# A change to a kernel

A Trainium2 kernel in Tile for eight cores. Each change is traced through the code before it is run; then its result is given, and at the end why.

## The reference

~~~python
import numpy as np
import jax
import jax.numpy as jnp
def _softmax(x, axis=-1):
    return jax.nn.softmax(x, axis=axis)
def _gelu(x):
    return jax.nn.gelu(x, approximate=True)
def _silu(x):
    return jax.nn.silu(x)
def _sigmoid(x):
    return jax.nn.sigmoid(x)
def _layernorm(x, axis=-1, eps=1e-5):
    m = jnp.mean(x, axis=axis, keepdims=True)
    v = jnp.var(x, axis=axis, keepdims=True)
    return (x - m) / jnp.sqrt(v + eps)
def _scatter_add(tgt, idx, src, axis=0):
    return tgt.at[idx].add(src)
def _segment_sum(src, seg, n):
    return jax.ops.segment_sum(src, seg, n)
kernel_name = 'mk_conv_preact_d2_conv_nchw512_fcde54'
def setup_float32(seed: int = 0):
    np.random.seed(seed)
    _w = jnp.asarray
    def _rec_inputs():
        import jax
        import jax.numpy as jnp
        _gk = jax.random.key(0)
        x = -0.0002928 + 1 * jax.random.normal(jax.random.fold_in(_gk, 1), (8, 512, 32, 32), jnp.float32)
        return x
    x = _rec_inputs()
    def _L0_conv_setup():
        import jax, jax.numpy as jnp
        import numpy as np
        N_GROUPS = 32
        N_HEADS = 8
        GN_EPS = 1e-05
        key = jax.random.key(0)
        k1, k2, k3 = jax.random.split(key, 3)
        B, C, H, W = (8, 512, 32, 32)
        x = jax.random.normal(k1, (B, C, H, W), dtype=jnp.float32)
        gn_w = jnp.ones((C,), dtype=jnp.float32)
        gn_b = jnp.zeros((C,), dtype=jnp.float32)
        qkv_w = jax.random.normal(k2, (3 * C, C), dtype=jnp.float32) * 0.02
        qkv_b = jnp.zeros((3 * C,), dtype=jnp.float32)
        proj_w = jax.random.normal(k3, (C, C), dtype=jnp.float32) * 0.02
        proj_b = jnp.zeros((C,), dtype=jnp.float32)
        return {'x': x, 'gn_w': gn_w, 'gn_b': gn_b, 'qkv_w': qkv_w, 'qkv_b': qkv_b, 'proj_w': proj_w, 'proj_b': proj_b}
    _L0_conv_all = _L0_conv_setup()
    _L0_conv_in = {k: v for k, v in _L0_conv_all.items() if k in ('gn_w', 'gn_b', 'qkv_w', 'qkv_b', 'proj_w', 'proj_b', )}
    del _L0_conv_all
    def _L1_conv_setup():
        import jax, jax.numpy as jnp
        import numpy as np
        B, C, H, W = (4, 512, 32, 32)
        HEADS = 8
        EPS = 1e-05
        key = jax.random.key(0)
        ks = jax.random.split(key, 9)
        s = 1.0 / np.sqrt(C)
        return {'x': jax.random.normal(ks[0], (B, C, H, W), dtype=jnp.float32), 'w_q': jax.random.normal(ks[1], (C, C), dtype=jnp.float32) * s, 'w_k': jax.random.normal(ks[2], (C, C), dtype=jnp.float32) * s, 'w_v': jax.random.normal(ks[3], (C, C), dtype=jnp.float32) * s, 'w_head': jax.random.normal(ks[4], (HEADS, HEADS), dtype=jnp.float32) * (1.0 / np.sqrt(HEADS)), 'in_gamma': jnp.ones((HEADS,), dtype=jnp.float32) + 0.1 * jax.random.normal(ks[5], (HEADS,), dtype=jnp.float32), 'in_beta': 0.1 * jax.random.normal(ks[6], (HEADS,), dtype=jnp.float32), 'w_proj': jax.random.normal(ks[7], (C, C), dtype=jnp.float32) * s, 'b_proj': 0.02 * jax.random.normal(ks[8], (C,), dtype=jnp.float32)}
    _L1_conv_all = _L1_conv_setup()
    _L1_conv_in = {k: v for k, v in _L1_conv_all.items() if k in ('w_q', 'w_k', 'w_v', 'w_head', 'in_gamma', 'in_beta', 'w_proj', 'b_proj', )}
    del _L1_conv_all
    return {
        "x": x,
        "L0_conv_gn_w": _L0_conv_in["gn_w"],
        "L0_conv_gn_b": _L0_conv_in["gn_b"],
        "L0_conv_qkv_w": _L0_conv_in["qkv_w"],
        "L0_conv_qkv_b": _L0_conv_in["qkv_b"],
        "L0_conv_proj_w": _L0_conv_in["proj_w"],
        "L0_conv_proj_b": _L0_conv_in["proj_b"],
        "L1_conv_w_q": _L1_conv_in["w_q"],
        "L1_conv_w_k": _L1_conv_in["w_k"],
        "L1_conv_w_v": _L1_conv_in["w_v"],
        "L1_conv_w_head": _L1_conv_in["w_head"],
        "L1_conv_in_gamma": _L1_conv_in["in_gamma"],
        "L1_conv_in_beta": _L1_conv_in["in_beta"],
        "L1_conv_w_proj": _L1_conv_in["w_proj"],
        "L1_conv_b_proj": _L1_conv_in["b_proj"],
    }
def reference_float32(x, L0_conv_gn_w, L0_conv_gn_b, L0_conv_qkv_w, L0_conv_qkv_b, L0_conv_proj_w, L0_conv_proj_b, L1_conv_w_q, L1_conv_w_k, L1_conv_w_v, L1_conv_w_head, L1_conv_in_gamma, L1_conv_in_beta, L1_conv_w_proj, L1_conv_b_proj):
    import jax
    import jax.numpy as jnp
    def _L0_conv_ref(x, gn_w, gn_b, qkv_w, qkv_b, proj_w, proj_b):
        import jax, jax.numpy as jnp
        import numpy as np
        N_GROUPS = 32
        N_HEADS = 8
        GN_EPS = 1e-05
        b, c, h, w = x.shape
        t = h * w
        xf = x.reshape(b, c, t)
        xg = xf.reshape(b, N_GROUPS, c // N_GROUPS * t)
        mean = jnp.mean(xg, axis=-1, keepdims=True)
        var = jnp.var(xg, axis=-1, keepdims=True)
        normed = ((xg - mean) * jax.lax.rsqrt(var + GN_EPS)).reshape(b, c, t)
        normed = normed * gn_w[None, :, None] + gn_b[None, :, None]
        qkv = jnp.einsum('oc,bct->bot', qkv_w, normed) + qkv_b[None, :, None]
        q, k, v = jnp.split(qkv, 3, axis=1)
        ch = c // N_HEADS
        scale = 1.0 / np.sqrt(np.sqrt(ch)).astype(np.float32)
        q = (q * scale).reshape(b * N_HEADS, ch, t)
        k = (k * scale).reshape(b * N_HEADS, ch, t)
        v = v.reshape(b * N_HEADS, ch, t)
        weight = jnp.einsum('bct,bcs->bts', q, k)
        weight = jax.nn.softmax(weight.astype(jnp.float32), axis=-1).astype(q.dtype)
        a = jnp.einsum('bts,bcs->bct', weight, v).reshape(b, c, t)
        out = jnp.einsum('oc,bct->bot', proj_w, xf + a) + proj_b[None, :, None]
        return out.reshape(b, -1, h, w)
    def _L1_conv_ref(x, w_q, w_k, w_v, w_head, in_gamma, in_beta, w_proj, b_proj):
        import jax, jax.numpy as jnp
        import numpy as np
        B, C, H, W = (4, 512, 32, 32)
        HEADS = 8
        EPS = 1e-05
        b, c, h, w = x.shape
        heads = w_head.shape[0]
        hd = c // heads
        t = h * w
        scale = hd ** (-0.5)
        xf = x.reshape(b, c, t)
        q = jnp.einsum('oc,bct->bot', w_q, xf).reshape(b, heads, hd, t)
        k = jnp.einsum('oc,bct->bot', w_k, xf).reshape(b, heads, hd, t)
        v = jnp.einsum('oc,bct->bot', w_v, xf).reshape(b, heads, hd, t)
        attn = jnp.einsum('bhdq,bhdT->bhqT', q, k) * scale
        attn = jnp.einsum('gh,bhqT->bgqT', w_head, attn)
        attn = jax.nn.softmax(attn, axis=-1)
        mean = jnp.mean(attn, axis=(-2, -1), keepdims=True)
        var = jnp.var(attn, axis=(-2, -1), keepdims=True)
        attn = (attn - mean) / jnp.sqrt(var + EPS)
        attn = attn * in_gamma[None, :, None, None] + in_beta[None, :, None, None]
        out = jnp.einsum('bhqT,bhdT->bhqd', attn, v)
        out = out.reshape(b, t, c)
        out = out @ w_proj.T + b_proj
        return out.transpose(0, 2, 1).reshape(b, c, h, w)
    def _gn(v, G=32, eps=1e-5):
        B_, C_, H_, W_ = v.shape
        g = v.reshape(B_, G, C_ // G, H_, W_)
        m = jnp.mean(g, axis=(2, 3, 4), keepdims=True)
        s = jnp.var(g, axis=(2, 3, 4), keepdims=True)
        return ((g - m) / jnp.sqrt(s + eps)).reshape(v.shape)
    def _ln_c(v, eps=1e-6):
        m = jnp.mean(v, axis=1, keepdims=True)
        s = jnp.var(v, axis=1, keepdims=True)
        return (v - m) / jnp.sqrt(s + eps)
    def _ln_t(v, eps=1e-5):
        m = jnp.mean(v, axis=-1, keepdims=True)
        s = jnp.var(v, axis=-1, keepdims=True)
        return (v - m) / jnp.sqrt(s + eps)
    def _to_tokens(v):
        B_, C_, H_, W_ = v.shape
        return v.reshape(B_, C_, H_ * W_).transpose(0, 2, 1)
    def _from_tokens(t, like):
        B_, C_, H_, W_ = like.shape
        return t.transpose(0, 2, 1).reshape(B_, C_, H_, W_)
    x = x + _L0_conv_ref(_gn(x), L0_conv_gn_w, L0_conv_gn_b, L0_conv_qkv_w, L0_conv_qkv_b, L0_conv_proj_w, L0_conv_proj_b)
    x = x + _L1_conv_ref(_gn(x), L1_conv_w_q, L1_conv_w_k, L1_conv_w_v, L1_conv_w_head, L1_conv_in_gamma, L1_conv_in_beta, L1_conv_w_proj, L1_conv_b_proj)
    return x
def setup_inputs():
    return {k: jnp.asarray(v).astype(jnp.bfloat16) for k, v in setup_float32(0).items()}
def reference(**inputs):
    out = reference_float32(**{k: v.astype(jnp.float32) for k, v in inputs.items()})
    return jax.tree.map(lambda v: v.astype(jnp.bfloat16), out)
~~~

## The kernel

This version passes the check below. Parts that the changes do not touch are left out, as marked.

~~~python
from concourse import bass, mybir
from concourse.libnrt import PhysicalAddress, get_dma_mask_from_physical, logical_to_physical_core_id
F32 = mybir.dt.float32
BF = mybir.dt.bfloat16
ACTF = mybir.ActivationFunctionType
ALU = mybir.AluOpType
AX = mybir.AxisListType
Z_LO = 2.0**-40
Z_HI = 2.0**40
ALL_OK = 128.0 * 128.0
PE = mybir.EngineType.PE
POOL = mybir.EngineType.Pool
P = 128
C = 512
T = 1024
H = 8
D = 64
CT = C // P
TT = T // P
def input_shard_spec():
    return {}
def kernel(tc, ins, outs):
    nc = tc.nc
    out = outs[0]
    x_d = ins["x"].rearrange("b (ct p) h w -> p (b ct) (h w)", p=P)
    const = tc.sbuf_pool(name="const", bufs=1)
    keep = tc.sbuf_pool(name="keep", bufs=1)
    with const as const:
        with keep as keep, tc.manual_schedule(engines={PE}):
            tiles = _body(tc, nc, ins, out, x_d, const, keep)
        _exact(tc, nc, ins, out, x_d, tiles)
def _body(tc, nc, ins, out, x_d, const, keep):
    mm = nc.tensor.matmul
    dve = nc.vector
    act = nc.scalar
    pool = nc.gpsimd
    ps_cm = tc.psum_pool(name="ps", bufs=1)
    psum = ps_cm.__enter__()
    ring = [psum.tile([P, 1024], F32, name=f"ring{i}") for i in range(3)]
    turn = [0]
    def big():
        turn[0] += 1
        return ring[turn[0] % 3]
    def small(shape, dtype=F32, name="small"):
        return psum.tile(shape, dtype, name=name, tag="small", bufs=2)
    l0_cm = tc.sbuf_pool(name="l0", bufs=1)
    l0 = l0_cm.__enter__()
    x_sb = l0.tile([P, CT, T], BF, name="x_sb")
    pid = nc.sync.partition_id()
    for ct in range(CT):
        nc.sync.dma_start(out=x_sb[:, ct, :], in_=x_d[:, bass.ds(pid * CT + ct, 1), :].rearrange("p o t -> p (o t)"))
    qkvT = l0.tile([P, CT, 3 * C], BF, name="qkvT")
    wq = ins["L0_conv_qkv_w"]
    for o, n in ((0, 128), (512, 128), (1024, 512), (640, 384), (128, 384)):
        nc.sync.dma_start_transpose(out=qkvT[:, :, o : o + n], in_=wq[o : o + n, :])
    pjT = l0.tile([P, CT, C], BF, name="pjT")
    nc.sync.dma_start_transpose(out=pjT[:], in_=ins["L0_conv_proj_w"][:, :])
    w1T = []
    for k in ("L1_conv_w_q", "L1_conv_w_k", "L1_conv_w_v", "L1_conv_w_proj"):
        t = keep.tile([P, CT, C], BF, name="T" + k, tag=f"w1T{len(w1T)}")
        nc.sync.dma_start_transpose(out=t[:], in_=ins[k][:, :])
        w1T.append(t)
    cols_raw = const.tile([P, 28], BF, name="cols_raw")
    cols = const.tile([P, 28], F32, name="cols")
    col = {}
    off = 0
    for k, n in (("L0_conv_gn_w", CT), ("L0_conv_gn_b", CT), ("L0_conv_qkv_b", 12), ("L0_conv_proj_b", CT),
                 ("L1_conv_b_proj", CT)):
        nc.scalar.dma_start(out=cols_raw[:, off : off + n], in_=ins[k].rearrange("(n p) -> p n", p=P))
        col[k] = cols[:, off : off + n]
        off += n
    rows_raw = const.tile([P, 2, H], BF, name="rows_raw")
    rows = const.tile([P, 2, H], F32, name="rows")
# ... lines 74 to 78 left out
    wcol_raw = const.tile([P, H], BF, name="wcol_raw")
    for h in range(H):
        src = ins["L1_conv_w_head"][:, h : h + 1].rearrange("g o -> o g").broadcast_to([16, H])
        nc.scalar.dma_start(out=wcol_raw[16 * h : 16 * h + 16, :], in_=src)
    def spin(n, src):
        ps = small([P, 512], name="spin")
        for _ in range(n):
            mm(ps[:], src[:, 0:P], src[:, 0:512], start=True, stop=True)
    gmat = const.tile([P, 8, 16], F32, name="gmat")
    pool.memset(gmat[:], 1.0 / 16.0)
# ... lines 89 to 93 left out
    neg_half = const.tile([P, 4], F32, name="neg_half")
    pool.memset(neg_half[:], -0.5)
    ident = const.tile([P, P], BF, name="ident")
# ... lines 97 to 99 left out
    ones_f = const.tile([P, P], F32, name="ones_f")
    pool.memset(ones_f[:], 1.0)
    ones_b = const.tile([P, 1], BF, name="ones_b")
    pool.memset(ones_b[:], 1.0)
    def rpow(o):
        n = o.shape[-1]
        pool.tensor_tensor(out=o, in0=o, in1=neg_half[:, 0:n], op=ALU.pow)
    def group_sums(mv, ct):
        m, v = mv[:, ct, 0:1], mv[:, ct, 1:2]
        dve.scalar_tensor_tensor(out=v, in0=m, scalar=m, in1=v, op0=ALU.mult, op1=ALU.add)
    def group_mm(mv, ct):
        ps = small([P, 2], name="gn_ps")
        mm(ps[:], gmat2, mv[:, ct, :], start=True, stop=True)
        return ps
    bst = keep.tile([P, CT, 2, 6], F32, name="bst")
    mv0 = keep.tile([P, CT, 2], F32, name="mv0")
    nv0 = keep.tile([P, CT], F32, name="nv0")
    g0 = keep.tile([P, CT], F32, name="g0")
    rr0 = keep.tile([P, CT, 2], F32, name="rr0")
    ab0 = keep.tile([P, CT, 3], F32, name="ab0")
    xn = l0.tile([P, CT, T], BF, name="xn")
    x1 = l0.tile([P, CT, T], BF, name="x1")
# ... lines 122 to 127 left out
        ps = group_mm(mv0, ct)
# ... lines 129 to 148 left out
    dmod = const.tile([P, 16], F32, name="dmod")
    dve.tensor_reduce(out=dmod[:], in_=ident[:].rearrange("p (h q) -> p q h", q=16), axis=AX.X, op=ALU.add)
    wi = const.tile([P, H, 16], BF, name="wi")
    dve.tensor_tensor(out=wi[:], in0=wcol_raw[:].unsqueeze(2).broadcast_to([P, H, 16]),
                      in1=dmod[:].unsqueeze(1).broadcast_to([P, H, 16]), op=ALU.mult)
    evac_rr = [0]
    def copy_any(o, i):
        evac_rr[0] += 1
        if evac_rr[0] % 8 in (1, 4, 6):
            act.copy(out=o, in_=i)
        else:
            dve.tensor_copy(o, i)
    qT = l0.tile([P, CT, T], BF, name="qT")
    kT = l0.tile([P, CT, T], BF, name="kT")
    v1 = l0.tile([P, TT, H, D + 1], BF, name="v1")
    pool.memset(v1[:, :, :, D : D + 1], 1.0)
    def qk_piece(dst, off, hp, th):
        ps = small([P, 512], name="qk_ps")
        o = off + hp
        for ct in range(CT):
            mm(ps[:], qkvT[:, ct, o * P : o * P + P], xn[:, ct, th * 512 : th * 512 + 512],
               start=ct == 0, stop=ct == CT - 1)
        dve.tensor_scalar(out=dst[:, hp, th * 512 : th * 512 + 512], in0=ps[:], scalar1=qkvb[:, o : o + 1],
                          scalar2=None, op0=ALU.add)
    def v_piece(dst, xin, w, woff, tt, eng):
        ps = small([P, 512], name="v_ps")
        for ct in range(CT):
            mm(ps[:], xin[:, ct, tt * P : tt * P + P], w[:, ct, woff : woff + 512],
               start=ct == 0, stop=ct == CT - 1)
        o = dst[:, tt, :, 0:D]
        i = ps[:].rearrange("p (h d) -> p h d", d=D)
        if eng == 0:
            act.copy(out=o, in_=i)
        else:
            dve.tensor_copy(o, i)
    def wave(jobs, xin, evac, between=()):
        pss = [big() for _ in jobs]
        for ct in range(CT):
            for (w, o), ps in zip(jobs, pss):
                for th in range(2):
                    mm(ps[:, th * 512 : th * 512 + 512], w[:, ct, o : o + P], xin[:, ct, th * 512 : th * 512 + 512],
                       start=ct == 0, stop=ct == CT - 1)
            if ct < len(between):
                between[ct]()
        for i, ps in enumerate(pss):
            evac(i, ps)
    def evac_qk0(i, ps):
        dst, o = ((qT, 0), (kT, 4))[i]
        for th in range(2):
            sl = slice(th * 512, th * 512 + 512)
            if i == 0:
                dve.tensor_scalar(out=dst[:, 0, sl], in0=ps[:, sl], scalar1=qkvb[:, o : o + 1], scalar2=None, op0=ALU.add)
            else:
                act.activation(dst[:, 0, sl], ps[:, sl], ACTF.Identity, bias=qkvb[:, o : o + 1], scale=1.0)
    spin(9, x_sb[:, 3, :])
    wave([(qkvT, 0), (qkvT, 512)], xn, evac_qk0)
    a_nat = l0.tile([P, TT, C], BF, name="a_nat")
    rall = keep.tile([P, 2, H, TT], F32, name="rall")
    rall0 = rall[:, 0]
    y0 = l0.tile([P, CT, T], BF, name="y0")
    xp = keep.tile([P, CT, T], BF, name="xp")
    bst1 = keep.tile([P, CT, 2, 6], F32, name="bst1")
    def a_transpose(tb):
        ps = small([P, CT, P], BF, name="at_ps")
        for ct in range(CT):
            nc.tensor.transpose(ps[:, ct, :], a_nat[:, tb, ct * P : ct * P + P], ident[:])
        dve.tensor_tensor(out=y0[:, :, tb * P : tb * P + P], in0=ps[:], in1=x1[:, :, tb * P : tb * P + P], op=ALU.add)
    def proj0(ot, th):
        ps = small([P, 512], name="pj_ps")
        sl = slice(th * 512, th * 512 + 512)
        for ct in range(CT):
            mm(ps[:], pjT[:, ct, ot * P : ot * P + P], y0[:, ct, sl], start=ct == 0, stop=ct == CT - 1)
        dve.scalar_tensor_tensor(out=xp[:, ot, sl], in0=ps[:], scalar=pb0[:, ot : ot + 1], in1=x_sb[:, ot, sl],
                                 op0=ALU.add, op1=ALU.add)
        dve.bn_stats(out=bst1[:, ot, th, :], in_=xp[:, ot, sl])
    fillers = {}
    def add_filler(g, t, fn, *args):
        fillers.setdefault((g, t), []).append(lambda: fn(*args))
    for tt in range(TT):
        add_filler(0, tt // 2, v_piece, v1, xn, qkvT, 2 * C, tt, 1)
    for hp in range(1, 4):
        add_filler(hp - 1, 1, qk_piece, kT, 4, hp, 0)
        add_filler(hp - 1, 2, qk_piece, kT, 4, hp, 1)
        add_filler(hp - 1, 3, qk_piece, qT, 0, hp, 0)
        add_filler(hp + 2, 1, qk_piece, qT, 0, hp, 1)
    for i in range(4):
        add_filler(5 + (i + 1) // 4, (i + 1) % 4, a_transpose, i)
        add_filler(6 + (2 * i + 1) // 4, (2 * i + 1) % 4, proj0, i, 0)
    ep_cm = tc.sbuf_pool(name="ep0", bufs=3)
    ep = ep_cm.__enter__()
    groups = [(qh, hp) for qh in range(2) for hp in range(4)]
    def av0_piece(state, k):
        e, qh, hp = state["e"], state["qh"], state["hp"]
        hh, qb = k // 4, k % 4
        h = 2 * hp + hh
        if qb == 0:
            state["po"] = small([P, 4, D + 1], name="av_ps")
        po = state["po"]
        for t in range(TT):
            mm(po[:, qb, :], e[:, t, hh, qb * P : qb * P + P], v1[:, t, h, :], start=t == 0, stop=t == TT - 1)
        if qb == 3:
            r = rall0[:, h, qh * 4 : qh * 4 + 4]
# ... lines 251 to 254 left out
    for gi, (qh, hp) in enumerate(groups):
        e = ep.tile([P, TT, 2, 512], BF, name="e0")
        for pr2 in range(4):
            pss = [big(), big()]
            for j in range(2):
                t = 2 * pr2 + j
                for hh in range(2):
                    pr = slice(64 * hh, 64 * hh + 64)
                    mm(pss[j][:, hh * 512 : hh * 512 + 512], kT[pr, hp, t * P : t * P + P],
                       qT[pr, hp, qh * 512 : qh * 512 + 512], start=True, stop=True)
                act.activation(e[:, t, :, :].rearrange("p a b -> p (a b)"), pss[j][:], ACTF.Exp, scale=0.125)
            if gi > 0 and (gi > 1 or pr2 > 0):
                for _ in range(2):
                    avq.pop(0)()
            for fn in fillers.get((gi, pr2), ()):
                fn()
        st = dict(e=e, qh=qh, hp=hp)
        avq += [lambda st=st, k=k: av0_piece(st, k) for k in range(TT)]
    for fn in avq:
        fn()
    for tb in range(4, 8):
        a_transpose(tb)
    mv1 = keep.tile([P, CT, 2], F32, name="mv1")
    mr1 = keep.tile([P, CT, 4], F32, name="mr1")
    sx = keep.tile([P, CT], BF, name="sx")
    dsx = keep.tile([P, CT], F32, name="dsx")
# ... lines 281 to 283 left out
    def gn1_head(ot):
        dve.bn_aggr(out=mv1[:, ot, :], in_=bst1[:, ot, :, :])
        group_sums(mv1, ot)
    def gn1_var(ot):
        ps = group_mm(mv1, ot)
        m, r, b, nv = (mr1[:, ot, k : k + 1] for k in range(4))
        dve.tensor_copy(m, ps[:, 0:1])
        dve.scalar_tensor_tensor(out=nv, in0=m, scalar=m, in1=ps[:, 1:2], op0=ALU.mult, op1=ALU.subtract)
        dve.tensor_scalar(out=r, in0=nv, scalar1=-1.0, scalar2=eps, op0=ALU.mult, op1=ALU.add)
        rpow(r)
    def gn1_apply(ot):
        m, r, b, nv = (mr1[:, ot, k : k + 1] for k in range(4))
        dve.scalar_tensor_tensor(out=b, in0=m, scalar=-1.0, in1=r, op0=ALU.mult, op1=ALU.mult)
        if ot % 2:
            dve.tensor_scalar(out=x2[:, ot, :], in0=xp[:, ot, :], scalar1=r, scalar2=b, op0=ALU.mult, op1=ALU.add)
        else:
            act.activation(x2[:, ot, :], xp[:, ot, :], ACTF.Identity, bias=b, scale=r)
    x2 = keep.tile([P, CT, T], BF, name="x2", tag="x2o")
    for ot in range(4):
# ... lines 303 to 310 left out
    spin(2, w1T[0][:, 0, :])
    gn1_apply(2)
    gn1_apply(3)
    ep_cm.__exit__(None, None, None)
    l0_cm.__exit__(None, None, None)
    l1 = l1_cm.__enter__()
    q2 = l1.tile([P, CT, T], BF, name="q2")
    k2 = l1.tile([P, CT, T], BF, name="k2")
    v2 = l1.tile([P, TT, H, D + 1], BF, name="v2")
    pool.memset(v2[:, :, :, D : D + 1], 1.0)
    s_keep = l1.tile([P, 4, 8, T], BF, name="s_keep")
    rall1 = rall[:, 1]
    okm = keep.tile([P, 2 * H * TT], F32, name="okm")
    okc = keep.tile([P, 1], F32, name="okc")
    oks = keep.tile([P, 1], F32, name="oks")
    oka = keep.tile([P, 8], F32, name="oka")
    pool.memset(oka[:], ALL_OK)
    bad = const.tile([P, 1], mybir.dt.int32, name="bad")
    sqall = keep.tile([P, H, 8], F32, name="sqall")
    sp_cm = tc.sbuf_pool(name="sp", bufs=2)
    sp = sp_cm.__enter__()
    sn_cm = tc.sbuf_pool(name="sn", bufs=4)
    sn = sn_cm.__enter__()
    ep1_cm = tc.sbuf_pool(name="ep1", bufs=2)
    ep1 = ep1_cm.__enter__()
    s_of = {}
    nats = {}
    def s_piece(r, hp, th, on_act=False):
        if r not in s_of:
            s_of[r] = s_keep[:, r] if r < 4 else sp.tile([P, 8, T], BF, name="s_tmp")
        if th == 0:
            nats[r, hp] = sn.tile([P, 2, T], BF, name="s_nat")
        nat = nats[r, hp]
        ps = big()
        sl = slice(th * 512, th * 512 + 512)
        for hh in range(2):
            pr = slice(64 * hh, 64 * hh + 64)
            mm(ps[:, hh * 512 : hh * 512 + 512], q2[pr, hp, r::8], k2[pr, hp, sl], start=True, stop=True)
        src = ps[:].rearrange("p (a b) -> p a b", a=2)
        if on_act:
            act.copy(out=nat[:, :, sl], in_=src)
        else:
            dve.tensor_copy(nat[:, :, sl], src)
        if th == 1:
            for hh in range(2):
                h = 2 * hp + hh
                nc.sync.dma_start(out=s_of[r][16 * h : 16 * h + 16, :, :], in_=nat[:, hh, :])
    def w1(*js):
        def evac(i, ps):
            dst, _, j = js[i]
            if dst is q2:
                act.copy(out=dst[:, j, :], in_=ps[:])
            else:
                dve.tensor_copy(dst[:, j, :], ps[:])
        wave([(w1T[w], j * P) for _, w, j in js], x2, evac)
    v2_ps = {}
    def v2_half(tt):
        j = tt % 2
        if j == 0:
            v2_ps[0] = big()
        ps = v2_ps[0]
        for ct in range(CT):
            mm(ps[:, j * 512 : j * 512 + 512], x2[:, ct, tt * P : tt * P + P], w1T[2][:, ct, :],
               start=ct == 0, stop=ct == CT - 1)
        if j == 1:
            o = v2[:, tt - 1 : tt + 1, :, 0:D]
            i = ps[:].rearrange("p (t h d) -> p t h d", t=2, d=D)
            if tt % 4 == 1:
                act.copy(out=o, in_=i)
            else:
                dve.tensor_copy(o, i)
    w1((k2, 1, 0), (q2, 0, 0), (k2, 1, 1))
    w1((q2, 0, 1))
    s_piece(4, 0, 0)
    w1((k2, 1, 2))
    s_piece(4, 0, 1)
    w1((q2, 0, 2))
    s_piece(4, 1, 0)
    w1((k2, 1, 3))
    s_piece(4, 1, 1)
    w1((q2, 0, 3))
    for tt in range(TT):
        s_piece(4 + tt // 4, 2 * (1 - tt // 4) + tt % 4 // 2, tt % 2, tt % 2 == 0)
        v2_half(tt)
    wpT = w1T[3]
    vs = keep.tile([P, H], F32, name="vs")
    def vsum_piece():
        dve.tensor_tensor(out=dsx[:], in0=mv1[:, :, 0], in1=mr1[:, :, 1], op=ALU.mult)
        dve.tensor_tensor(out=dsx[:], in0=dsx[:], in1=mr1[:, :, 2], op=ALU.add)
        dve.tensor_scalar(out=sx[:], in0=dsx[:], scalar1=float(T), scalar2=None, op0=ALU.mult)
        ps = big()
        for hh in range(2):
            for g in range(H):
                for ct in range(CT):
                    mm(ps[64 * hh : 64 * hh + 64, g : g + 1], w1T[2][:, ct, g * D : g * D + D], sx[:, ct : ct + 1],
                       start=ct == 0, stop=ct == CT - 1)
        dve.tensor_copy(vs[:], ps[:, 0:H])
    def residual_bias():
        for ct in range(CT):
            pool.tensor_scalar(out=xp[:, ct, :], in0=xp[:, ct, :], scalar1=pb1[:, ct : ct + 1], scalar2=None, op0=ALU.add)
    o_nat = keep.tile([P, H, 8, D], BF, name="o_nat", tag="x2o")
    def mix_piece(e, r, grp, tp):
        ps = big()
        psv = ps[:].rearrange("p (t g lo hi) -> p t g lo hi", t=2, g=4, hi=8)
        for t in range(2):
            for hi in range(8):
                mm(psv[:, t, :, :, hi], s_of[r][:, hi, (2 * tp + t) * P : (2 * tp + t) * P + P],
                   wi[:, 4 * grp : 4 * grp + 4, :], start=True, stop=True)
        act.activation(e[:, 2 * tp : 2 * tp + 2, :, :].rearrange("p t g q -> p (t g q)"), ps[:], ACTF.Exp, scale=0.125)
    def sq_piece(e, e2, tp, eng):
        s = slice(2 * tp, 2 * tp + 2)
        eng.tensor_tensor(out=e2[:, s], in0=e[:, s], in1=e[:, s], op=ALU.mult)
    def av1(st, g):
        if "po" not in st:
            st["po"] = small([P, 4, D + 2], name="av1_ps")
        for t in range(TT):
            mm(st["po"][:, g, 0 : D + 1], st["e"][:, t, g, :], v2[:, t, 4 * st["grp"] + g, :], start=t == 0, stop=t == TT - 1)
    def sq1(st, gl):
        po = st["po"]
        for g in gl:
            for t in range(TT):
                mm(po[:, g, D + 1 : D + 2], st["e2"][:, t, g, :], ones_b[:], start=t == 0, stop=t == TT - 1)
    def fold1(st):
        po, grp, r = st["po"], st["grp"], st["r"]
        gs = slice(4 * grp, 4 * grp + 4)
        c = (r + 4) % 8
        rr = rall1[:, gs, c]
        dve.reciprocal(out=rr, in_=po[:, :, D])
        if r == 3:
            w = fw[grp]
            dve.tensor_tensor(out=w[:], in0=rr, in1=rr, op=ALU.mult)
            dve.tensor_tensor(out=w[:], in0=w[:], in1=po[:, :, D + 1], op=ALU.mult)
        else:
            dve.tensor_copy(sqall[:, gs, c], po[:, :, D + 1])
        dve.tensor_tensor(out=o_nat[:, gs, r, :], in0=po[:, :, 0:D], in1=rr.unsqueeze(2).broadcast_to([P, 4, D]), op=ALU.mult)
    units = [(r, g) for r in (4, 5, 6, 7) for g in (0, 1)] + [(r, 0) for r in range(4)] + [(r, 1) for r in range(4)]
    s_sched = {}
    s_list = [(5, 2), (5, 3)] + [(r, hp) for r in (0, 6) for hp in range(4)] + [(1, 0), (1, 1)]
    s_list += [(7, hp) for hp in range(4)] + [(1, 2), (1, 3)] + [(r, hp) for r in (2, 3) for hp in range(4)]
    n_of = [3] * 6 + [2, 2, 2, 1, 1]
    for i, n in enumerate(n_of):
        s_sched[i] = [(r, hp, th) for r, hp in s_list[:n] for th in range(2)]
        s_list = s_list[n:]
    fw = [keep.tile([P, 4], F32, name=f"fw{g}") for g in range(2)]
    fp = [keep.tile([P, 4], F32, name=f"fp{g}") for g in range(2)]
    ft = keep.tile([P, 4, 7], F32, name="ft")
    al = [keep.tile([P, 4], F32, name=f"al{g}") for g in range(2)]
    cf = keep.tile([P, 4], F32, name="cf")
    cv = [keep.tile([P, 4], F32, name=f"cv{g}") for g in range(2)]
    oT = keep.tile([P, 4, CT, P], BF, name="oT", tag="w1T0")
    yo = [keep.tile([P, CT, 512], BF, name=f"yo{g}", tag=f"w1T{g + 1}") for g in range(2)]
    def fin_partial(grp):
        gs = slice(4 * grp, 4 * grp + 4)
        dve.tensor_tensor(out=ft[:], in0=rall1[:, gs, 0:7], in1=rall1[:, gs, 0:7], op=ALU.mult)
        dve.tensor_tensor(out=ft[:], in0=ft[:], in1=sqall[:, gs, 0:7], op=ALU.mult)
        dve.tensor_reduce(out=fp[grp][:], in_=ft[:], axis=AX.X, op=ALU.add)
    def fin_stats(grp):
        gs = slice(4 * grp, 4 * grp + 4)
        ps = big()[:, 0:4]
        mm(ps, ones_f[:], fp[grp][:], start=True, stop=False)
        mm(ps, ones_f[:], fw[grp][:], start=False, stop=True)
        dve.tensor_scalar(out=al[grp][:], in0=ps, scalar1=1.0 / (T * T), scalar2=eps - 1.0 / (T * T),
                          op0=ALU.mult, op1=ALU.add)
        rpow(al[grp][:])
        dve.tensor_tensor(out=al[grp][:], in0=al[grp][:], in1=gam[:, gs], op=ALU.mult)
        dve.scalar_tensor_tensor(out=cf[:], in0=al[grp][:], scalar=-1.0 / T, in1=bet[:, gs], op0=ALU.mult, op1=ALU.add)
        dve.tensor_tensor(out=cv[grp][:], in0=cf[:], in1=vs[:, gs], op=ALU.mult)
    tr_ps = {}
    def fin_tr(grp):
        ps = big()[:].bitcast(BF).rearrange("p (g c t) -> p g c t", g=4, c=CT)
        tr_ps[grp] = ps
        for g in range(4):
            on = o_nat[:, 4 * grp + g].rearrange("p r d -> p (r d)")
            for ct in range(CT):
                nc.tensor.transpose(ps[:, g, ct, :], on[:, ct * P : ct * P + P], ident[:])
    def fin_evac(grp):
        for g in range(4):
            a, c = al[grp][:, g : g + 1], cv[grp][:, g : g + 1]
            if g % 2:
                act.activation(oT[:, g], tr_ps[grp][:, g], ACTF.Identity, bias=c, scale=a)
            else:
                dve.tensor_scalar(out=oT[:, g], in0=tr_ps[grp][:, g], scalar1=a, scalar2=c, op0=ALU.mult, op1=ALU.add)
    def fin_proj(grp, ot):
        ps = big()[:, 0:512]
        for ct in range(CT):
            mm(ps, wpT[:, ct, ot * P : ot * P + P], oT[:, :, ct, :], start=ct == 0, stop=ct == CT - 1)
        dve.tensor_tensor(out=yo[grp][:, ot, :], in0=ps, in1=xp[:, ot, grp * 512 : grp * 512 + 512], op=ALU.add)
    def out_view(ot, grp):
        return out[:, ot * P : ot * P + P].rearrange("b p h w -> p b (h w)")[:, :, grp * 512 : grp * 512 + 512]
    def count_ok():
        r = rall[:].rearrange("p a h t -> p (a h t)")
        dve.tensor_scalar(out=okm[:], in0=r, scalar1=Z_LO, scalar2=None, op0=ALU.is_ge)
        dve.scalar_tensor_tensor(out=okm[:], in0=r, scalar=Z_HI, in1=okm[:], op0=ALU.is_le, op1=ALU.mult)
        dve.tensor_reduce(out=okc[:], in_=okm[:], axis=AX.X, op=ALU.add)
    def sum_ok():
        ps = big()[:, 0:1]
        mm(ps, ones_f[:], okc[:], start=True, stop=True)
        dve.tensor_copy(oks[:], ps)
        dve.tensor_copy(oka[:, 0:1], oks[:])
    coll = {}
    def open_coll(grp):
        recv = [s_of[6][:], s_of[7][:]] if grp == 0 else [s_keep[:, 0], s_keep[:, 1]]
        whole = recv if grp == 0 else [s_keep[:, 0:2]]
        if grp:
            whole.append(oka[:])
        cm = tc.collective(replica_groups=[list(range(8))], shared_outs=whole, sems=5, alternate_barrier_sems=True)
        coll[grp] = (cm, cm.__enter__(), recv)
    def send(grp):
        cm, cc, recv = coll[grp]
        def slot(ot, lo, hi):
            return recv[ot // 2].rearrange("p b (a t) -> p b a t", a=2)[:, lo:hi, ot % 2, :]
        for arm in tc.SwitchCoreId([POOL], n=256):
            rank = arm.logical % 8
            base = arm.logical - rank
            phys = [logical_to_physical_core_id(base + r, arm.node_id_4, trn_type="TRN2") for r in range(8)]
            pa = PhysicalAddress.from_phys(phys[0], node_id=arm.node_id_4)
            if rank:
                mask = get_dma_mask_from_physical(arm.pa.phys, phys[0])
                for ot in range(4):
                    cc.remote_dma(slot(ot, rank, rank + 1).rearrange("p b t -> p (b t)"), yo[grp][:, ot],
                                  remote_sem=cc.sems[ot], pid=pa.pnc, routing_id=pa.rid, dma_engine_mask=mask)
                if grp:
                    cc.remote_dma(oka[:, rank : rank + 1], oks[:], remote_sem=cc.sems[4], pid=pa.pnc,
                                  routing_id=pa.rid, dma_engine_mask=mask)
            else:
                total = sum(bin(get_dma_mask_from_physical(ph, phys[0])).count("1") for ph in phys[1:])
                cc.wait_entry_barrier(synchronizes=recv)
                for ot in range(4):
                    cc.wait_inc(cc.sems[ot], total, acquire=[slot(ot, 1, 8)])
                if grp:
                    cc.wait_inc(cc.sems[4], total, acquire=[oka[:]])
        cm.__exit__(None, None, None)
        for ot in range(4):
            nc.sync.dma_start(out=out_view(ot, grp)[:, 0, :], in_=yo[grp][:, ot])
        for ot in range(4):
            eng = nc.scalar if grp else nc.sync
            eng.dma_start(out=out_view(ot, grp)[:, 1:8], in_=slot(ot, 1, 8))
    extra = {(1, 0): [residual_bias], (1, 3): [vsum_piece], (12, 2): [lambda: fin_partial(0)],
             (13, 0): [lambda: fin_stats(0)], (13, 1): [lambda: fin_tr(0)], (13, 2): [lambda: fin_evac(0)],
             (13, 3): [lambda: fin_proj(0, 0)], (14, 0): [lambda: fin_proj(0, 1), lambda: open_coll(0)],
             (14, 1): [lambda: fin_proj(0, 2)], (14, 2): [lambda: fin_proj(0, 3), lambda: send(0)],
             (15, 1): [lambda: open_coll(1)]}
    prev = None
    fold = []
    for i, (r, grp) in enumerate(units):
        e = ep1.tile([P, TT, 4, P], BF, name="e1")
        e2 = ep1.tile([P, TT, 4, P], BF, name="e2")
        ss = list(s_sched.get(i, []))
        for tp in range(4):
            mix_piece(e, r, grp, tp)
            if len(ss) >= 2 * (4 - tp) or (tp < 3 and ss):
                s_piece(*ss.pop(0), on_act=False)
                s_piece(*ss.pop(0), on_act=tp % 2 == 0)
            if tp == 0 and fold:
                fold1(fold.pop())
            if tp > 0:
                sq_piece(e, e2, tp - 1, pool if tp % 2 == 1 and i < 8 else dve)
            elif prev is not None:
                sq_piece(prev["e"], prev["e2"], 3, dve)
            if prev is not None:
                av1(prev, tp)
            if prev is not None and tp >= 2:
                sq1(prev, (2 * tp - 4, 2 * tp - 3))
            if tp == 3 and i == 12:
                fold1(prev)
            for fn in extra.get((i, tp), ()):
                fn()
        assert not ss
        if prev is not None and i != 12:
            fold.append(prev)
        prev = dict(e=e, e2=e2, r=r, grp=grp)
    fold1(fold.pop())
    fin_partial(1)
    sq_piece(prev["e"], prev["e2"], 3, dve)
    for g in range(4):
        av1(prev, g)
    sq1(prev, (0, 1, 2, 3))
    fold1(prev)
    fin_stats(1)
    fin_tr(1)
# ... lines 591 to 604 left out
    ps_cm.__exit__(None, None, None)
    return dict(bad=bad, ident=ident, gmat=gmat2, half=neg_half, ones=ones_f, gnw=gnw, gnb=gnb, qkvb=qkvb, pb0=pb0, pb1=pb1,
                gam=gam, bet=bet)
def _exact(tc, nc, ins, out, x_d, k):
    mm = nc.tensor.matmul
    dve = nc.vector
    act = nc.scalar
    pool = nc.gpsimd
    eps = 1e-5
    flag = nc.values_load(k["bad"][0:1, 0:1], min_val=0, max_val=1)
    with tc.sbuf_pool(name="ex1", bufs=1) as s1, tc.sbuf_pool(name="ex2", bufs=2) as s2, tc.psum_pool(name="exp", bufs=2) as pp:
        with tc.If(flag != 0):
            wT = {}
            for name, n in (("L0_conv_qkv_w", 12), ("L0_conv_proj_w", 4), ("L1_conv_w_q", 4), ("L1_conv_w_k", 4),
                            ("L1_conv_w_v", 4), ("L1_conv_w_proj", 4)):
                wT[name] = s1.tile([P, CT, n * P], BF, name="e" + name)
# ... lines 621 to 623 left out
            wh_raw = s1.tile([P, CT, H], BF, name="wh_raw")
            wh = s1.tile([P, CT, H], F32, name="wh")
            for h in range(H):
                src = ins["L1_conv_w_head"][:, h : h + 1].rearrange("g o -> o g").broadcast_to([64, H])
                nc.sync.dma_start(out=wh_raw[64 * (h % 2) : 64 * (h % 2) + 64, h // 2, :], in_=src)
            dve.tensor_copy(wh[:], wh_raw[:])
            with tc.For_i(0, 8, 1) as b:
                _exact_batch(nc, out, x_d, k, b, s1, s2, pp, wT, wh, mm, dve, act, pool, eps)
def _exact_batch(nc, out, x_d, k, b, s1, s2, pp, wT, wh, mm, dve, act, pool, eps):
    ident = k["ident"]
    def wide():
        return pp.tile([P, 1024], F32, name="xw", tag="xw", bufs=2)
    def bank(shape, dtype=F32):
        return pp.tile(shape, dtype, name="xb", tag="xb", bufs=3)
    def vec(name, n=CT):
        return s1.tile([P, n], F32, name=name)
    def norm_stats(src, name):
        st = s1.tile([P, CT, 2, 6], F32, name=name + "s")
        mv = s1.tile([P, CT, 2], F32, name=name + "m")
        for ct in range(CT):
            for j in range(2):
                dve.bn_stats(out=st[:, ct, j, :], in_=src[:, ct, j * 512 : j * 512 + 512])
            dve.bn_aggr(out=mv[:, ct, :], in_=st[:, ct, :, :])
        sq, g, v, r, mr = vec(name + "q"), s1.tile([P, CT, 2], F32, name=name + "g"), vec(name + "v"), vec(name + "r"), vec(name + "x")
        dve.tensor_tensor(out=sq[:], in0=mv[:, :, 0], in1=mv[:, :, 0], op=ALU.mult)
        dve.tensor_tensor(out=mv[:, :, 1], in0=mv[:, :, 1], in1=sq[:], op=ALU.add)
        ps = bank([P, 2 * CT])
        mm(ps[:], k["gmat"], mv[:].rearrange("p a b -> p (a b)"), start=True, stop=True)
        dve.tensor_copy(g[:].rearrange("p a b -> p (a b)"), ps[:])
        dve.tensor_tensor(out=v[:], in0=g[:, :, 0], in1=g[:, :, 0], op=ALU.mult)
# ... lines 654 to 656 left out
        dve.tensor_tensor(out=mr[:], in0=g[:, :, 0], in1=r[:], op=ALU.mult)
        return v, r, mr
    def apply(dst, src, scale, shift, op):
        for ct in range(CT):
            dve.tensor_scalar(out=dst[:, ct, :], in0=src[:, ct, :], scalar1=scale[:, ct : ct + 1],
                              scalar2=shift[:, ct : ct + 1], op0=ALU.mult, op1=op)
    def linear(dst, w, off, src, bias):
        for o in range(CT):
            ps = wide()
            for th in range(2):
                for ct in range(CT):
                    mm(ps[:, th * 512 : th * 512 + 512], w[:, ct, off + o * P : off + o * P + P],
                       src[:, ct, th * 512 : th * 512 + 512], start=ct == 0, stop=ct == CT - 1)
            if bias is None:
                act.copy(out=dst[:, o, :], in_=ps[:])
            else:
                dve.tensor_scalar(out=dst[:, o, :], in0=ps[:], scalar1=bias[:, o : o + 1], scalar2=None, op0=ALU.add)
    def values(dst, w, off, src):
        for tt in range(TT):
            ps = bank([P, 512])
            for ct in range(CT):
                mm(ps[:], src[:, ct, tt * P : tt * P + P], w[:, ct, off : off + 512], start=ct == 0, stop=ct == CT - 1)
            act.copy(out=dst[:, tt, :], in_=ps[:])
    def softmax(ps, sq=None):
        mx = s2.tile([P, 4], F32, name="mx")
        e = s2.tile([P, T], BF, name="xe")
        dve.tensor_reduce(out=mx[:, 0:1], in_=ps[:], axis=AX.X, op=ALU.max)
        dve.tensor_scalar(out=mx[:, 1:2], in0=mx[:, 0:1], scalar1=-0.125, scalar2=None, op0=ALU.mult)
        act.activation(e[:], ps[:], ACTF.Exp, bias=mx[:, 1:2], scale=0.125)
        dve.tensor_reduce(out=mx[:, 2:3], in_=e[:], axis=AX.X, op=ALU.add)
        dve.reciprocal(out=mx[:, 3:4], in_=mx[:, 2:3])
        dve.tensor_scalar(out=e[:], in0=e[:], scalar1=mx[:, 3:4], scalar2=None, op0=ALU.mult)
        if sq is not None:
            e2 = s2.tile([P, T], F32, name="xe2")
            dve.tensor_tensor(out=e2[:], in0=e[:], in1=e[:], op=ALU.mult)
            dve.tensor_reduce(out=sq, in_=e2[:], axis=AX.X, op=ALU.add)
        return e
    def attend(e, v, h, dst):
        ps = bank([P, TT, P], BF)
        for t in range(TT):
            nc.tensor.transpose(ps[:, t, :], e[:, t * P : t * P + P], ident[:])
        et = s2.tile([P, TT, P], BF, name="xet")
        dve.tensor_copy(et[:], ps[:])
        po = bank([P, D])
        for t in range(TT):
            mm(po[:], et[:, t, :], v[:, t, h * D : h * D + D], start=t == 0, stop=t == TT - 1)
        act.copy(out=dst, in_=po[:])
    def act4(name):
        return s1.tile([P, CT, T], BF, name=name)
    xs, xn, q, kk, nat, y, xp = (act4("x" + n) for n in ("s", "n", "q", "k", "a", "y", "p"))
    v = s1.tile([P, TT, C], BF, name="xv")
    qg = act4("xqg")
# ... lines 709 to 723 left out
    values(v, w, 2 * C, xn)
    an = nat[:].rearrange("p c (t d) -> p (c t) d", d=C)
    for h in range(H):
        pr = slice(64 * (h % 2), 64 * (h % 2) + 64)
        for qb in range(TT):
            ps = wide()
            for th in range(2):
                mm(ps[:, th * 512 : th * 512 + 512], q[pr, h // 2, qb * P : qb * P + P],
                   kk[pr, h // 2, th * 512 : th * 512 + 512], start=True, stop=True)
            attend(softmax(ps), v, h, an[:, qb, h * D : h * D + D])
    dve.tensor_tensor(out=t2[:], in0=mr[:], in1=k["qkvb"][:, 8:12], op=ALU.subtract)
    apply(xn, xs, r, t2, ALU.subtract)
    for tb in range(TT):
        ps = bank([P, CT, P], BF)
        for ct in range(CT):
            nc.tensor.transpose(ps[:, ct, :], an[:, tb, ct * P : ct * P + P], ident[:])
# ... lines 740 to 749 left out
    ones = s1.tile([P, 1], BF, name="xone")
    pool.memset(ones[:], 1.0)
    ps = bank([P, H])
    for hh in range(2):
# ... lines 754 to 757 left out
    on = nat[:].rearrange("p c (g f) -> p (c g) f", f=512)
    sq = s1.tile([P, H, 8], F32, name="xsq")
# ... lines 760 to 771 left out
    ps = bank([P, H])
# ... lines 773 to 780 left out
        ps = bank([P, CT, P], BF)
# ... lines 782 to 791 left out
~~~

## The check

Each version is built for the chip and then run in the instruction-level simulator with its race detector on. The run must end, and the outputs must be finite and agree with the reference within bounds. A version can fail by a data race, a semaphore race, a deadlock, NaN or inf, wrong values, a read of memory that it has not written, or a refusal by the build. The simulator fills memory that was never written with NaN and refuses most reads of bytes that still belong to an earlier tile. Tile gives a tile its slot at its first write; tiles of one tag take their slots in the order in which the code first writes them, while other ready work may be reordered; a deadlock over slots is found when the kernel is built.

## Change 1, to the kernel above

~~~diff
--- before.py
+++ after.py
@@ -39,8 +39,11 @@
     ring = [psum.tile([P, 1024], F32, name=f"ring{i}") for i in range(3)]
     turn = [0]
     def big():
+        turn[0] += 3 - turn[0] % 2
+        return ring[turn[0] // 2 % 3]
+    def bank():
         turn[0] += 1
-        return ring[turn[0] % 3]
+        return ring[turn[0] // 2 % 3][:, turn[0] % 2 * 512 : turn[0] % 2 * 512 + 512]
     def small(shape, dtype=F32, name="small"):
         return psum.tile(shape, dtype, name=name, tag="small", bufs=2)
     l0_cm = tc.sbuf_pool(name="l0", bufs=1)
@@ -335,22 +338,22 @@
     ep1 = ep1_cm.__enter__()
     s_of = {}
     nats = {}
-    def s_piece(r, hp, th, on_act=False):
+    def s_piece(r, hp, th, on="va"):
         if r not in s_of:
             s_of[r] = s_keep[:, r] if r < 4 else sp.tile([P, 8, T], BF, name="s_tmp")
         if th == 0:
             nats[r, hp] = sn.tile([P, 2, T], BF, name="s_nat")
         nat = nats[r, hp]
-        ps = big()
+        pss = [bank(), bank()]
         sl = slice(th * 512, th * 512 + 512)
         for hh in range(2):
             pr = slice(64 * hh, 64 * hh + 64)
-            mm(ps[:, hh * 512 : hh * 512 + 512], q2[pr, hp, r::8], k2[pr, hp, sl], start=True, stop=True)
-        src = ps[:].rearrange("p (a b) -> p a b", a=2)
-        if on_act:
-            act.copy(out=nat[:, :, sl], in_=src)
-        else:
-            dve.tensor_copy(nat[:, :, sl], src)
+            mm(pss[hh], q2[pr, hp, r::8], k2[pr, hp, sl], start=True, stop=True)
+        for hh in range(2):
+            if on[hh] == "a":
+                act.copy(out=nat[:, hh, sl], in_=pss[hh])
+            else:
+                dve.tensor_copy(nat[:, hh, sl], pss[hh])
         if th == 1:
             for hh in range(2):
                 h = 2 * hp + hh
@@ -390,7 +393,7 @@
     s_piece(4, 1, 1)
     w1((q2, 0, 3))
     for tt in range(TT):
-        s_piece(4 + tt // 4, 2 * (1 - tt // 4) + tt % 4 // 2, tt % 2, tt % 2 == 0)
+        s_piece(4 + tt // 4, 2 * (1 - tt // 4) + tt % 4 // 2, tt % 2)
         v2_half(tt)
     wpT = w1T[3]
     vs = keep.tile([P, H], F32, name="vs")
@@ -409,14 +412,12 @@
         for ct in range(CT):
             pool.tensor_scalar(out=xp[:, ct, :], in0=xp[:, ct, :], scalar1=pb1[:, ct : ct + 1], scalar2=None, op0=ALU.add)
     o_nat = keep.tile([P, H, 8, D], BF, name="o_nat", tag="x2o")
-    def mix_piece(e, r, grp, tp):
-        ps = big()
-        psv = ps[:].rearrange("p (t g lo hi) -> p t g lo hi", t=2, g=4, hi=8)
-        for t in range(2):
-            for hi in range(8):
-                mm(psv[:, t, :, :, hi], s_of[r][:, hi, (2 * tp + t) * P : (2 * tp + t) * P + P],
-                   wi[:, 4 * grp : 4 * grp + 4, :], start=True, stop=True)
-        act.activation(e[:, 2 * tp : 2 * tp + 2, :, :].rearrange("p t g q -> p (t g q)"), ps[:], ACTF.Exp, scale=0.125)
+    def mix_piece(e, r, grp, t):
+        ps = bank()
+        psv = ps.rearrange("p (g lo hi) -> p g lo hi", g=4, hi=8)
+        for hi in range(8):
+            mm(psv[:, :, :, hi], s_of[r][:, hi, t * P : t * P + P], wi[:, 4 * grp : 4 * grp + 4, :], start=True, stop=True)
+        act.activation(e[:, t, :, :].rearrange("p g q -> p (g q)"), ps, ACTF.Exp, scale=0.125)
     def sq_piece(e, e2, tp, eng):
         s = slice(2 * tp, 2 * tp + 2)
         eng.tensor_tensor(out=e2[:, s], in0=e[:, s], in1=e[:, s], op=ALU.mult)
@@ -545,7 +546,7 @@
         for ot in range(4):
             eng = nc.scalar if grp else nc.sync
             eng.dma_start(out=out_view(ot, grp)[:, 1:8], in_=slot(ot, 1, 8))
-    extra = {(1, 0): [residual_bias], (1, 3): [vsum_piece], (12, 2): [lambda: fin_partial(0)],
+    extra = {(8, 3): [residual_bias], (10, 3): [vsum_piece], (12, 2): [lambda: fin_partial(0)],
              (13, 0): [lambda: fin_stats(0)], (13, 1): [lambda: fin_tr(0)], (13, 2): [lambda: fin_evac(0)],
              (13, 3): [lambda: fin_proj(0, 0)], (14, 0): [lambda: fin_proj(0, 1), lambda: open_coll(0)],
              (14, 1): [lambda: fin_proj(0, 2)], (14, 2): [lambda: fin_proj(0, 3), lambda: send(0)],
@@ -557,10 +558,11 @@
         e2 = ep1.tile([P, TT, 4, P], BF, name="e2")
         ss = list(s_sched.get(i, []))
         for tp in range(4):
-            mix_piece(e, r, grp, tp)
+            mix_piece(e, r, grp, 2 * tp)
             if len(ss) >= 2 * (4 - tp) or (tp < 3 and ss):
-                s_piece(*ss.pop(0), on_act=False)
-                s_piece(*ss.pop(0), on_act=tp % 2 == 0)
+                s_piece(*ss.pop(0))
+                s_piece(*ss.pop(0))
+            mix_piece(e, r, grp, 2 * tp + 1)
             if tp == 0 and fold:
                 fold1(fold.pop())
             if tp > 0:
~~~

### Trace

1. The hunks, in order.
   - `big()` now counts in half-slots and `bank()` is new. Both touch the three `ring` tiles of [P,1024] F32, that is 4096 bytes or two banks each.
   - `s_piece` takes two `bank()` results instead of one `big()`, and splits the evacuation by `on="va"`. It touches tag `s_nat`.
   - The `v2_half` loop drops its fourth `s_piece` argument.
   - `mix_piece` handles one `t` with one bank and one exponential of 512 columns into `e[:, t]`.
   - `extra` moves `residual_bias` from (1,0) to (8,3) and `vsum_piece` from (1,3) to (10,3).
   - The unit loop issues mix, the s pieces, then mix.

2. Counter arithmetic. `turn[0] += 3 - turn[0] % 2` from 0 gives 3 and `ring[1]`; the old code also began at `ring[1]`. From 3 it adds 2, giving 5 and `ring[2]`, then 7 and `ring[0]`. After any `big()` the counter is odd. `bank()` from 7 gives 8: slot 4 % 3 = 1, columns 0:512. The next gives 9: slot 1, columns 512:1024. From an even value, say 8, `big()` gives 11, slot 2, so a half-used slot would be skipped and not shared. Each half is 512 * 4 = 2048 bytes, exactly one bank. No `bank()` operand crosses a bank.

3. Parity in the units. Up to the units only `big()` calls and pairs of `bank()` occur, so unit 0 starts with an odd count. Each `tp` draws 1+1 banks, or 1+4+1 with two s pieces. Both are even, so `tp` always starts and ends odd. In the second case mix takes half 0 of slot k, the first s piece takes half 1 of k and half 0 of k+1, the second takes half 1 of k+1 and half 0 of k+2, and the second mix takes half 1 of k+2. All six banks are used once, and the next `tp` returns to the first.

4. Can the return deadlock the hand-ordered PE? The next write of a bank needs its last reader: an exponential, or an `act.copy`/`dve.tensor_copy`. Those need PE work already issued, the `e` slot, or an `s_nat` slot. An `e` slot with `bufs=2` in unit i+1 waits for `av1` of unit i-1, issued on PE during unit i, which precedes. An `s_nat` slot waits for two output DMAs whose sources come from earlier matmuls.

5. What do those DMAs wait for? They write `s_of[r]`. For r=6 the slot is that of r=4, read by the mixes of units 0 and 1. With `n_of`, unit 0 issues (5,2),(5,3),(0,0), unit 1 (0,1) to (0,3), and unit 2 (6,0) to (6,2). For r=7 the slot is that of r=5, read in units 2 and 3; unit 4 writes first. (6,3) falls in unit 3 before unit 4 reads r=6, and (7,3) in unit 5 before unit 6. (3,3) is in unit 10 before unit 11. Placing s pieces between the two mixes of a `tp` never puts a producer after its consumer.

6. Row tiles. `mm(pss[hh], q2[pr, hp, r::8], ...)` uses rows 0-63 for hh=0 and rows 64-127 for hh=1. The Trainium skill's PSUM page warns that different row tiles writing one bank at once collide. Do two such writes share a bank? Within one pair of s pieces the four banks differ. A bank met again has been evacuated by DVE or ACT in between, and the PE write waits on that read. The misaligned start (half 1 then half 0 of the next slot) changes nothing, since the pair still has two distinct banks.

7. Two readers at once. hh=0 is read by DVE and hh=1 by ACT. The same page makes collisions a matter of bank and quadrant; the two reads are in different banks. A following PE write goes to a third bank or waits for the bank's reader.

8. `s_nat` writes. `nat[:, 0, sl]` is written by DVE and `nat[:, 1, sl]` by ACT, at th=0 and th=1. The DMA for `nat[:, hh, :]` reads 1024 columns, covered by both halves. Both columns ranges are written before `th == 1` issues the DMA in code order, and Tile orders it after both writes. First writes of the tag stay in code order.

9. `mix_piece` shapes. `"p (g lo hi) -> p g lo hi", g=4, hi=8` of 512 gives lo=16. `psv[:, :, :, hi]` is [P,4,16], matching `wi[:, 4 * grp : 4 * grp + 4, :]`. Each hi writes columns g*128 + lo*8 + hi; eight trips cover 512 columns. Each has `start=True`, which clears bits but not data, so earlier columns stand. The exponential writes `e[:, t, :, :]` as 512 columns. For tp=0, t is 0 and 1; for tp=3, 6 and 7: all eight are written.

10. Readers of `e`. `sq_piece(e, e2, tp - 1, ...)` reads t = 2tp-2 and 2tp-1, mixed in the previous `tp`. `sq_piece(prev..., 3, dve)` and `av1(prev, tp)` read the finished unit. No reader precedes a mix.

11. `v2_half` holds `v2_ps[0]` over one s piece. At tt=0 the s piece takes slot a and `big()` takes a+1; at tt=1 the s piece takes a+2, then columns 512:1024 of a+1 are filled. At tt=2 the s piece is back on a, and `big()` on a+1 after the copy. `wave` with three jobs takes all three slots, as three `big()` calls. The held tile is not overwritten.

12. `vsum_piece` at (10,3). It reads `w1T[2]`, whose tag `w1T2` passes to `yo[1]`. That is first written by `fin_proj(1, ...)`, whose calls are in the left-out lines after `fin_tr(1)`; nothing printed writes it earlier. It also reads `mv1` and `mr1` in `keep`, and `sx`, not `x2`, so `o_nat` reusing tag `x2o` is harmless. `vs` is read first in `fin_stats(0)` at (13,0). Its PE matmuls wait for DVE to make `sx`, which needs no later PE work.

13. `residual_bias` at (8,3). GpSimd rewrites `xp` in SBUF in place. Earlier readers of `xp` are `gn1_apply` and the statistics; the next is `fin_proj(0, 0)` at (13,3). The pool squares run only for i<8, and `rpow` of `fin_stats(0)` comes at unit 13. The bias still lands once, before its reader.

14. Final phase. `fin_tr(0)` holds a slot from (13,1) to `fin_evac` at (13,2); the two mixes between take the next slot's halves. At (13,3) and (14,0) the one-bank `fin_proj` results take a whole slot each. The receive buffers `s_of[6]`, `s_of[7]`, `s_keep[:, 0]` and `s_keep[:, 1]` have last mixes in units 5, 7, 12 and 13, before `open_coll` at (14,0) and (15,1). The callers in lines 591 to 604 are not printed; `big()` keeps its form for them.

15. Weighing. No fault was found in slots, banks, shapes or order. The riskiest new access is the s piece spread over two slots with DVE and ACT reading apart; `[:, turn[0] % 2 * 512 : turn[0] % 2 * 512 + 512]` keeps each in its own bank. The remaining risk is scheduling in the builder. The forecast is a pass.

Verdict before the run: it passes the check (chance of passing: 89 in 100).

### Result

The version passed the check.

## Why change 1 passed

A near version produced NaN or inf:

~~~text
concourse.bass_interp.WorkerFailure: Worker process crashed during simulation: 1 (exit code 1), 2 (exit code 1), 3 (exit code 1), 4 (exit code 1), 5 (exit code 1), 6 (exit code 1), 7 (exit code 1), 8 (exit code 1)
Worker 1 raised bass_rust.NonfiniteError: ring1_106 has 96 nan elements, 0.146484375%
(The other workers' errors are in this exception's `raised`, and on stderr.)
~~~

From that version to this one:

~~~diff
--- before.py
+++ after.py
@@ -40,5 +40,5 @@
     turn = [0]
     def big():
-        turn[0] += 2 + turn[0] % 2
+        turn[0] += 3 - turn[0] % 2
         return ring[turn[0] // 2 % 3]
     def bank():
~~~

The easiest place to break is a `big()` tile held while `bank()` calls follow. `fin_tr(0)` stores its transposes at (13,1), and `fin_evac(0)` reads them at (13,2), after both `mix_piece` calls of that `tp`.

The line `turn[0] += 3 - turn[0] % 2` leaves the counter odd, say 2b+1. The next `bank()` then gives 2b+2, half 0 of the next slot, and the second mix takes that slot's other half. Slot b stays whole.

The near version's `turn[0] += 2 + turn[0] % 2` leaves the counter even, at 2b. The next `bank()` gives 2b+1, which is columns 512:1024 of slot b itself. The mix at (13,2) therefore overwrites the bank holding g = 2 and 3 of the transposes, in plain PE order and without a race. `fin_evac` reads the F32 scores as BF pairs, and some low half-words have the bit pattern of a NaN.

The message fits: 96 elements at 0.146484375% make 65,536, or 128 × 512, the size of one `tr_ps[grp][:, g]` operand. It names `ring1_106` and no instruction. A one-bank F32 read has the same size, but counted over the printed calls the near version's `fin_tr(0)` leaves the counter at 398, which is slot 199 and so `ring[1]`, and no other printed `big()` tile has a filled half overwritten by `bank()` before it is read. That points to `fin_evac` as the reader. The rule comes from the code's own counter arithmetic.

On a chip. No chip run of this version is shown, and a pass in the simulator leaves that open.

The trace in hindsight. Steps 2 and 14 decide: "After any `big()` the counter is odd", and for the slot held by `fin_tr(0)`, "the two mixes between take the next slot's halves". Step 14 thus reaches the exact pair that the near version breaks. Step 11 asks the same of `v2_ps`; there even the near counter would be harmless, since the s piece would take half 1 and be evacuated before `v2_half` fills it (read from the code; the near run ended before its outputs were compared). Steps 12 and 14 leave the calls after `fin_tr(1)` to lines that are not printed. The pass settles those for the simulator, and also the scheduling doubt of step 15.

To carry over. When a ring of PSUM tiles gains a half-slot allocator beside the whole-slot one, follow the counter's parity after a whole-slot call, and check each tile held across later half-slot calls.
